# A change to a kernel

A Trainium2 kernel in raw Bass. Each change is traced through the code before it is run; then its result is given, and at the end why.

## The inputs

From the reference program:

~~~python
kernel_name = 'mk_gnn_ffn_d2_gnn_r16_f707b8'
~~~

The reference program's inputs, by name, type and shape:

~~~text
x: float32 [3125, 256]
src: int32 [100000]
dst: int32 [100000]
edge_attr_64: float32 [100000, 64]
L0_gnn_W1: float32 [320, 512]
L0_gnn_b1: float32 [512]
L0_gnn_W2: float32 [512, 256]
L0_gnn_b2: float32 [256]
L0_ffn_gate_w: float32 [256, 16]
L0_ffn_gate_b: float32 [16]
L0_ffn_w1: float32 [16, 256, 512]
L0_ffn_w2: float32 [16, 256, 512]
L0_ffn_w3: float32 [16, 512, 256]
L1_gnn_W: float32 [256, 256]
L1_gnn_b: float32 [256]
L1_ffn_attention_mask: float32 [8, 1, 1, 256]
L1_ffn_wr: float32 [256, 1]
L1_ffn_br: float32 [1]
L1_ffn_w1: float32 [256, 1024]
L1_ffn_b1: float32 [1024]
L1_ffn_w2: float32 [1024, 256]
L1_ffn_b2: float32 [256]
~~~

## The kernel

This version passes the check below. Parts that the changes do not touch are left out, as marked.

~~~python
from contextlib import ExitStack
import concourse.bass as bass
from concourse import mybir
ALU = mybir.AluOpType
ACT = mybir.ActivationFunctionType
AX = mybir.AxisListType
F32 = mybir.dt.float32
BF16 = mybir.dt.bfloat16
F16 = mybir.dt.float16
I32 = mybir.dt.int32
U32 = mybir.dt.uint32
STOP = 9
SPLIT, SC_PRE, SC_L0, SC_MLP, SC_GAP, SC_MOE = 1000, 20, 2, 18, 20, 8
N = 3125
NT = 25
D = 256
NE = 100000
E0 = 782
EL = NE - 127 * E0
EC = 784
GE = 1024
NG = 98
NQ = NG + NT - 1
LASTROW = (NE - GE) // 8
PADS = NG * GE - NE
RA = 8
NX = 16
HID = 512
NS = 64
SC = 1024
NV = 26
VW = NV * 128
NA = NT * 128 * VW
PADNODE = 4095
KEEP = 1561
LNEPS = 1e-5
class Token:
    def __init__(self, sem, val):
        self.sem, self.val = sem, val
class Queues:
    def __init__(self, sems):
        self.sems = sems
        self.count = {e: 0 for e in sems}
        self.todo = {e: [] for e in ("sp", "act", "pool", "dve", "pe")}
        self.dcount = {}
        self.last = {}
    def put(self, eng, fn, *after, sig=True, chain=None):
        if chain is None:
            chain = eng == "dve"
        after = [a for a in after if a is not None]
        if chain and self.count[eng]:
            after.append(Token(self.sems[eng], self.count[eng]))
        if sig:
            self.count[eng] += 1
        self.todo[eng].append((fn, after, (self.sems[eng], 1) if sig else None))
        return Token(self.sems[eng], self.count[eng])
    def ahead(self, eng, fn, *after):
        self.todo[eng].append((fn, list(after), None))
    def dma(self, eng, sem, fn, *after):
        after = [a for a in after if a is not None]
        self.dcount[sem.name] = self.dcount.get(sem.name, 0) + 16
        self.todo[eng].append((fn, after, (sem, 16)))
        self.last[sem.name] = Token(sem, self.dcount[sem.name])
        return self.last[sem.name]
    def dma_if(self, eng, flag, moves, *after):
        toks = []
        for sem, _ in moves:
# ... lines 68 to 70 left out
        def go(e):
            with e.If(flag(e)):
                for sem, start in moves:
                    start(e).then_inc(sem, 16)
            with e.Else():
                for sem, _ in moves:
                    e.sem_inc(sem, 16)
        self.todo[eng].append((go, [a for a in after if a is not None], None))
        return toks
    def landed(self):
        return list(self.last.values())
    def run(self, eng, e):
        seen = {}
        for fn, after, inc in self.todo[eng]:
            for t in after:
                if seen.get(t.sem.name, 0) < t.val:
                    e.wait_ge(t.sem, t.val)
                    seen[t.sem.name] = t.val
            ins = fn(e)
            if inc:
                ins.then_inc(*inc)
def program(nc, x, src, dst, attr, gW1, gb1, gW2, gb2, gate_w, gate_b, ew1, ew2, ew3,
            cW, cb, amask, wr, br, fw1, fb1, fw2, fb2, out):
    ctx = ExitStack()
    with ctx:
        def sb(name, shape, dt=F32):
            return ctx.enter_context(nc.sbuf_tensor(name, shape, dt))
        def sem(name):
            return ctx.enter_context(nc.semaphore(name))
        PS = [ctx.enter_context(nc.psum_tensor(f"ps{i}", [128, 512], F32)) for i in range(8)]
        q = Queues({e: sem("s_" + e) for e in ("act", "pool", "dve", "pe")})
        put, dma = q.put, q.dma
        def V(fn, *after, **k):
            return put("dve", fn, *after, **k)
        def A(fn, *after, **k):
            return put("act", fn, *after, **k)
        def P(fn, *after, **k):
            return put("pe", fn, *after, **k)
        def G(fn, *after, **k):
            return put("pool", fn, *after, **k)
        X = sb("X", [128, NT, D])
        XB = sb("XB", [128, NT, D])
        ident = sb("ident", [128, 128])
        iof = sb("iof", [128, 128])
        iop = sb("iop", [128, 1])
        tri = sb("tri", [128, 128])
        low = sb("low", [128, 128])
        ones = sb("ones", [128, 128])
# ... lines 119 to 123 left out
        b2g = sb("b2g", [128, D])
# ... lines 125 to 137 left out
        st6 = sb("st6", [128, NT, 6])
        mv = sb("mv", [128, NT, 2])
        rs = sb("rs", [128, NT])
        nm = sb("nm", [128, NT])
# ... lines 142 to 144 left out
        HB = 24512
        arena = sb("arena", [128, HB])
        epsc = sb("epsc", [128, 1])
        class Cut:
            def __init__(self, at=0):
                self.at = at
            def __call__(self, shape, dt=F32, parts=128):
# ... lines 152 to 162 left out
                if len(shape) == 2:
                    v = v.rearrange("p (a b) -> p a b", b=shape[1])
                elif len(shape) == 3:
                    v = v.rearrange("p (a b c) -> p a b c", b=shape[1], c=shape[2])
                return v
        xs_d = nc.dram_tensor("xs_scr", [NS * 128, D], F32).ap()
        ys_d = nc.dram_tensor("ys_scr", [NS * 128, D], F32).ap()
        yt_d = nc.dram_tensor("yt_scr", [NT * 128, D], F32).ap()
        a_d = nc.dram_tensor("a_scr", [NA], F16).ap()
        dp_d = nc.dram_tensor("dp_scr", [NG * GE], I32).ap()
        wt_d = nc.dram_tensor("wt_scr", [NT * 128], F32).ap()
        def bc(ap, axis, n):
            v = ap.unsqueeze(axis)
            shape = list(v.shape)
            shape[axis] = n
            return v.broadcast_to(shape)
        s_ld = [sem(f"s_ld{i}") for i in range(8)]
        ca = Cut()
        azero = ca([VW], F16)
        early = ca.at
        dsti, srci, vi, v2, s1, s2 = (ca([EC], I32) for _ in range(6))
        junk = ca([EC], BF16)
# ... lines 185 to 187 left out
        t_azm = G(lambda e: e.memset(azero, 0.0))
        def edges(s_, to, frm):
            k = V(lambda e: e.memset(to[:, EL:EC], PADNODE))
            dma("sp", s_, lambda e: e.dma_start(to[0:127, 0:E0], frm[0:127 * E0].rearrange("(p c) -> p c", c=E0)), k)
            return dma("sp", s_, lambda e: e.dma_start(to[127:128, 0:EL], frm[127 * E0:NE].rearrange("(p c) -> p c", c=EL)))
        t_dst = edges(s_ld[0], dsti, dst)
# ... lines 194 to 203 left out
        for t in range(NT):
            t_az = dma("sp", s_az, lambda e, t=t: e.dma_start(
                a_d[t * 128 * VW:(t + 1) * 128 * VW].rearrange("(p c) -> p c", c=VW), azero), t_azm)
        s_z = sem("s_z")
        azf = arena[:, 0:512]
        for i in range(32):
            t_zero = dma("sp", s_z, lambda e, i=i: e.dma_start(
                xs_d[i * 256:(i + 1) * 256, :].rearrange("(p r) d -> p (r d)", p=128), azf), t_azm)
        for i in range(5):
            t_zero = dma("sp", s_z, lambda e, i=i: e.dma_start(
                yt_d[i * 640:(i + 1) * 640, :].rearrange("(p r) d -> p (r d)", p=128), arena[:, 0:1280]), t_azm)
        t_xz = V(lambda e: e.memset(X[:, NT - 1, :], 0.0))
        t_edges = [t_dst, t_src]
        s_x = sem("s_x")
        dma("act", s_x, lambda e: e.dma_start(X[:, 0:NT - 1, :], x[0:(NT - 1) * 128, :].rearrange("(t p) d -> p t d", p=128)),
            *t_edges)
        t_x = dma("act", s_x, lambda e: e.dma_start(X[0:N - (NT - 1) * 128, NT - 1, :], x[(NT - 1) * 128:N, :]), t_xz)
        row = lambda v: v.rearrange("(a n) -> a n", a=1)
        dma("act", s_ld[2], lambda e: e.dma_start(w1a[:, :], gW1[0:64, :]))
# ... lines 223 to 227 left out
        t_w0 = dma("act", s_ld[2], lambda e: e.dma_start(gb[:, :], row(gate_b).broadcast_to([128, NX])))
# ... lines 229 to 234 left out
        t_w1 = dma("act", s_ld[3], lambda e: e.dma_start(fb2r[:, :], row(fb2).broadcast_to([128, D])))
        def iota(ap, pattern, base=0, cm=0):
            return G(lambda e: e.iota(ap, pattern=pattern, base=base, channel_multiplier=cm,
                                      allow_small_or_imprecise_dtypes=True))
# ... lines 239 to 241 left out
        ios = ca([NT - 1])
# ... lines 243 to 257 left out
        t_io = iota(io64[:, :], [[1, NS]])
        V(lambda e: e.memset(ones[:, :], 1.0))
        V(lambda e: e.memset(epsc[:, :], LNEPS))
        V(lambda e: e.tensor_scalar(ident[:, :], iof[:, :], iop[:, 0:1], None, ALU.is_equal), t_io)
        V(lambda e: e.tensor_scalar(tri[:, :], iof[:, :], iop[:, 0:1], None, ALU.is_gt))
        V(lambda e: e.tensor_scalar(low[:, :], iof[:, :], iop[:, 0:1], None, ALU.is_lt))
        t_cst = V(lambda e: e.tensor_scalar(padc[:, :], iop[:, :], float(N - (NT - 1) * 128), None, ALU.is_ge))
        cur = [keyA, keyB]
        v0 = sb("v0", [128, 1])
        slo = sb("slo", [128, EC], BF16)
        shi = sb("shi", [128, EC], BF16)
        acnt = sb("acnt", [128, EC], F16)
        vidx = sb("vidx", [128, NV], U32)
        def stage(kbit, jbit):
            a, b = cur
            j = 1 << jbit
            if kbit >= 10:
                va = a[:, :].rearrange("p (m two j) -> p m two j", two=2, j=j)
                vb = b[:, :].rearrange("p (m two j) -> p m two j", two=2, j=j)
                V(lambda e: e.tensor_tensor(vb[:, :, 0, :], va[:, :, 0, :], va[:, :, 1, :], ALU.min))
                V(lambda e: e.tensor_tensor(vb[:, :, 1, :], va[:, :, 0, :], va[:, :, 1, :], ALU.max), chain=False)
            else:
                k = 1 << kbit
                va = a[:, :].rearrange("p (g up m two j) -> p g up m two j", up=2, two=2, j=j, m=k // (2 * j))
                vb = b[:, :].rearrange("p (g up m two j) -> p g up m two j", up=2, two=2, j=j, m=k // (2 * j))
                ops = [(0, 0, ALU.min), (0, 1, ALU.max), (1, 0, ALU.max), (1, 1, ALU.min)]
                for i, (up, w, op) in enumerate(ops):
                    V(lambda e, up=up, w=w, op=op: e.tensor_tensor(
                        vb[:, :, up, :, w, :], va[:, :, up, :, 0, :], va[:, :, up, :, 1, :], op), chain=(i == 0))
            cur.reverse()
# ... lines 288 to 293 left out
        V(lambda e: e.tensor_scalar(vi, vi, 7, None, ALU.logical_shift_right))
        V(lambda e: e.scalar_tensor_tensor(key, s1, float(128 * VW), s2, ALU.mult, ALU.add))
        V(lambda e: e.scalar_tensor_tensor(key, v2, float(VW), key, ALU.mult, ALU.add))
        V(lambda e: e.scalar_tensor_tensor(key, vi, 128.0, key, ALU.mult, ALU.add))
        V(lambda e: e.tensor_tensor(v0[:, :], dsti[:, 0:1], iop[:, :], ALU.add), chain=False)
        V(lambda e: e.tensor_copy(slo[:, :], s2))
        t_sk = V(lambda e: e.tensor_copy(shi[:, :], s1))
        def sort_rows(a, b):
            for kbit in range(a, b):
                for jbit in range(kbit - 1, -1, -1):
                    stage(kbit, jbit)
        sort_rows(1, 10)
        cntp = ca([NT - 1])
        sta = ca([NT - 1])
        S = ca([NT])
        hq = ca([NQ])
# ... lines 310 to 314 left out
        qlast = ca([NT], I32)
        r1 = Cut(ca.at)([6, 512])
        Di = ca([GE], I32)
        Df = ca([GE])
        ca([1024])
        drel = ca([NQ, 8], BF16)
        tmp = ca([NQ])
        for h in range(1, NT):
            t = A(lambda e, h=h: e.activation(junk, dsti, ACT.Sign, bias=ios[:, h - 1:h], scale=2.0,
                                              accum_out=cntp[:, h - 1:h]), t_dst, t_io, chain=True)
        t = P(lambda e: e.matmul(PS[3][:, 0:NT - 1], ones[:, :], cntp, start=True, stop=True), t, t_cst)
        V(lambda e: e.tensor_scalar(sta, PS[3][:, 0:NT - 1], -0.5, 64.0 * EC, ALU.mult, ALU.add), t)
        fl = big.rearrange("p a b -> p (a b)")[:, 0:(NT - 1) * (NG - 1)].rearrange("p (a b) -> p a b", b=NG - 1)
        V(lambda e: e.tensor_tensor(fl, bc(sta, 2, NG - 1), bc(iog, 1, NT - 1), ALU.is_ge))
        V(lambda e: e.tensor_reduce(S[:, 1:NT], fl, AX.X, ALU.add))
        V(lambda e: e.memset(S[:, 0:1], 0.0))
        V(lambda e: e.tensor_tensor(S[:, 1:NT], S[:, 1:NT], ioh, ALU.add))
# ... lines 332 to 339 left out
        V(lambda e: e.tensor_reduce(hq, big, AX.X, ALU.add))
        V(lambda e: e.tensor_tensor(tmp, ioq, hq, ALU.subtract))
        t_goff = V(lambda e: e.tensor_scalar(goff, tmp, 128.0, float(LASTROW), ALU.mult, ALU.min))
        V(lambda e: e.tensor_tensor(keep[:, 1:NQ], hq[:, 1:NQ], hq[:, 0:NQ - 1], ALU.is_equal))
        V(lambda e: e.tensor_scalar(qlast[:, 0:NT - 1], S[:, 1:NT], -1.0, None, ALU.add))
        t_ql = V(lambda e: e.memset(qlast[:, NT - 1:NT], NQ - 1))
        sort_rows(10, 11)
        srt, same = cur
        V(lambda e: e.memset(same[:, 0:1], 0.0))
        V(lambda e: e.tensor_tensor(same[:, 1:EC + 1], srt[:, 1:EC + 1], srt[:, 0:EC], ALU.is_equal))
        V(lambda e: e.tensor_tensor_scan(acnt[:, :], same[:, 0:EC], ones[:, 0:1].broadcast_to([128, EC]), 0.0,
                                         ALU.mult, ALU.add))
        aidx = srt[:, 0:EC].bitcast(U32)
        t_idx = V(lambda e: e.scalar_tensor_tensor(aidx, same[:, 1:EC + 1], float(1 << 24), srt[:, 0:EC],
                                                   ALU.mult, ALU.add))
        s_A = [sem(f"s_A{i}") for i in range(4)]
        t_A = [None] * 4
        done = [0]
        def scatter(n):
            for c in range(done[0], min(done[0] + n, E0)):
                t_A[c % 4] = dma("pool", s_A[c % 4], lambda e, c=c: e.indirect_dma_start(
                    a_d.rearrange("(a b) -> a b", b=1), bass.IndirectOffsetOnAxis(ap=aidx[:, c:c + 1], axis=0),
                    acnt[:, c:c + 1], None, bounds_check=NA - 1, oob_is_err=False), t_idx, t_az)
            done[0] = min(done[0] + n, E0)
# ... lines 364 to 366 left out
        for hf in range(2):
            for r in range(4):
                t = P(lambda e, hf=hf, r=r: e.transpose(PS[4 + hf][:, r * NQ:(r + 1) * NQ], Dr[:, 4 * hf + r, :],
                                                        ident[0:NQ, 0:NQ]), t_Df)
            t_dr.append(V(lambda e, hf=hf: e.tensor_copy(
                drel[:, :, 4 * hf:4 * hf + 4], PS[4 + hf][:, 0:4 * NQ].rearrange("p (r q) -> p q r", q=NQ)), t))
        def ln_stats(t, *after):
            V(lambda e: e.bn_stats(st6[:, t, :], X[:, t, :]), *after)
            return V(lambda e: e.bn_aggr(mv[:, t, :], st6[:, t, :]))
        def ln_scale(a, b, after):
            k = A(lambda e: e.activation(rs[:, a:b], mv[:, a:b, 1], ACT.Sqrt, bias=epsc[:, 0:1]), after)
            V(lambda e: e.reciprocal(rs[:, a:b], rs[:, a:b]), k)
            return ln_shift(a, b)
        def ln_shift(a, b):
            return V(lambda e: e.scalar_tensor_tensor(nm[:, a:b], mv[:, a:b, 0], -1.0, rs[:, a:b], ALU.mult, ALU.mult))
        def ln_apply(t, dest, *after):
            return A(lambda e: e.activation(dest, X[:, t, :], ACT.Identity, bias=nm[:, t:t + 1], scale=rs[:, t:t + 1]),
                     *after)
        for t in range(NT):
            k = ln_stats(t, t_x)
        k = ln_scale(0, NT, k)
        t_xh0 = [ln_apply(t, XB[:, t, :], k) for t in range(NT)]
        ring = ca([RA, 512])
        DB = 6
        lo = ca([DB, 8, 65], BF16)
        oh = ca([DB, 128, 8], BF16)
        store = Cut(early)([NQ, 65])
        agg = sb("agg", [128, NT, 65])
        s_ring = [sem(f"s_ring{i}") for i in range(RA)]
# ... lines 396 to 403 left out
        def load_attr(k):
            def go(e):
                r = e.value_load(goff[0:1, k:k + 1], min_val=0, max_val=LASTROW)
                return e.dma_start(ring[:, k % RA, :], attr_v[bass.ds(r, 128), :])
            t_ld[k] = dma("sp", s_ring[k % RA], go, t_goff, t_mm.get(k - RA))
        def split_attr(k):
            s, a = k % DB, k % RA
            on = G if k // 2 % SPLIT == SPLIT - 1 else V
            t_r1[k] = on(lambda e: e.tensor_tensor(r1f[:, s:s + 2, :, :], ringf[:, a:a + 2, :, :], ringb[:, a:a + 2, :, :, 1],
                                                   ALU.subtract), t_ld[k], t_ld[k + 1], t_mm.get(k - DB + 1), *t_dr,
                          chain=False)
        qv = {}
        def note_last(h):
            def go(e):
                qv[h] = e.value_load(qlast[0:1, h:h + 1], min_val=0, max_val=NQ - 1)
            q.ahead("dve", go, t_ql)
# ... lines 420 to 423 left out
        def keep_sum(j):
            if j == 0:
                t_st[j] = V(lambda e: e.tensor_copy(store[:, 0, :], PS[0][:, 0:65]), t_mm[0])
            else:
                t_st[j] = V(lambda e: e.scalar_tensor_tensor(
                    store[:, j, :], store[:, j - 1, :], keep[:, j:j + 1], PS[j % 4][:, 0:65], ALU.mult, ALU.add), t_mm[j],
                    t_st[j - 1], chain=False)
# ... lines 431 to 456 left out
                keep_sum(k - 1)
        keep_sum(NQ - 2)
        keep_sum(NQ - 1)
        t_xb = [G(lambda e, t=t: e.tensor_tensor(X[:, t, :], X[:, t, :], b2g[:, :], ALU.add), t_xh0[t], t_w0)
                for t in range(NT)]
        V(lambda e: e.memset(agg[:, 0, 0:1], 0.0), t_az, t_zero)
        for h in range(NT):
            t_pk = V(lambda e, h=h: e.tensor_copy(agg[:, h, :], store[:, bass.ds(qv[h], 1), :].rearrange("p a b -> p (a b)")),
                     t_st[NQ - 1], chain=(h == 0))
        cn = sb("cn", [128, NT])
        V(lambda e: e.tensor_scalar(cn[:, :], agg[:, :, 64], 1.0, None, ALU.max))
        V(lambda e: e.reciprocal(cn[:, :], cn[:, :]))
        t_agg = V(lambda e: e.tensor_tensor(agg[:, :, 0:64], agg[:, :, 0:64], bc(cn[:, :], 2, 64), ALU.mult))
        t_l0 = t_agg
        ca = Cut()
        CT = ca([2, 3, 512])
        HT = ca([2, 4, 512])
# ... lines 474 to 479 left out
        mlp_end = ca.at
        groups = [list(range(a, min(a + 4, NT))) for a in range(0, NT, 4)]
        t_ct, t_ht, t_tp, t_hmm, t_omm, t_x1, t_xh1, t_lg = {}, {}, {}, {}, {}, {}, {}, {}
# ... lines 483 to 487 left out
            def count(c):
                for r in range(8):
                    t_d[c] = P(lambda e, c=c, r=r: e.matmul(
                        PS[7][:, 0:NT], ohl[:, c % 4, :, r], ohh[:, (c // 2) % 3, 8 * (c % 2) + r, :],
                        start=(c == 0 and r == 0), stop=(c == EC // 8 - 1 and r == 7)),
                        oh_tok[c], t_hh[c // 2], free.get(7), sig=(r == 7))
# ... lines 494 to 514 left out
        def step_bg(n):
            for _ in range(n):
                next(bg, None)
        free = {}
        def turned(bank, tiles, src_of, parts, *after):
            n = 128 * len(tiles)
            for j, t in enumerate(tiles):
                k = P(lambda e, j=j, t=t: e.transpose(PS[bank][0:parts, j * 128:(j + 1) * 128], src_of(t), ident[:, :]),
                      free.get(bank), *after, sig=(j == len(tiles) - 1))
            return k, n
# ... lines 525 to 540 left out
        def hidden(gi):
            g, s = groups[gi], gi % 2
            n = 128 * len(g)
            for c in range(4):
# ... lines 545 to 551 left out
                t_ht[(gi, c)] = A(lambda e, c=c, z=z: e.activation(HT[:, s, c, 0:n], z[:, 0:n], ACT.Relu,
                                                                   bias=b1g[:, c:c + 1]), k, t_omm.get(gi - 2))
                transposes(gi + 1, (c,) if c < 3 else ())
                if c % 2:
                    step_bg(1)
            t_hmm[gi] = k
        def output(gi):
            g, s = groups[gi], gi % 2
            for j, t in enumerate(g):
                z = PS[2 + 3 * (t % 2)][:, 0:256]
                for c in range(4):
                    k = P(lambda e, j=j, c=c, z=z: e.matmul(z, HT[:, s, c, j * 128:(j + 1) * 128], w2g[:, c, :],
                                                            start=(c == 0), stop=(c == 3)), t_ht[(gi, c)],
                          t_x1.get(t - 2), sig=(c == 3))
                t_x1[t] = V(lambda e, t=t, z=z: e.tensor_tensor(X[:, t, :], X[:, t, :], z, ALU.add), k, t_xb[t])
                kk = ln_stats(t)
                if j < 2:
                    gate_turn(gi - 1, j)
            if len(g) < 2:
                gate_turn(gi - 1, 1)
            t_omm[gi] = k
            kk = ln_scale(g[0], g[-1] + 1, kk)
            for t in g:
                t_xh1[t] = ln_apply(t, XB[:, t, :], t_tp[(gi, 2)], kk)
        def gate_turn(gi, c):
            if not 0 <= gi < len(groups):
                return
            g = groups[gi]
            k, n = turned(c, g, lambda t, c=c: XB[:, t, c * 128:(c + 1) * 128], 128, t_xh1[g[-1]])
            free[c] = t_lg[("c", gi, c)] = A(lambda e, c=c, n=n: e.activation(XT1[:, c, 0:n], PS[c][:, 0:n],
                                                                              ACT.Identity), k,
                                             t_lg.get(("m", gi - 1)), t_l0)
# ... lines 584 to 601 left out
        mlp_end = ca.at
        def two_best(gi):
            a, b = groups[gi][0], groups[gi][-1] + 1
            V(lambda e: e.tensor_reduce(sm[:, a:b], lg[:, a:b, :], AX.X, ALU.max))
            k = V(lambda e: e.tensor_tensor(ex[:, a:b, :], lg[:, a:b, :], bc(sm[:, a:b], 2, NX), ALU.subtract))
            k = A(lambda e: e.activation(ex[:, a:b, :], ex[:, a:b, :], ACT.Exp), k)
            V(lambda e: e.tensor_reduce(sm[:, a:b], ex[:, a:b, :], AX.X, ALU.add), k)
            V(lambda e: e.reciprocal(sm[:, a:b], sm[:, a:b]))
            V(lambda e: e.tensor_tensor(ex[:, a:b, :], ex[:, a:b, :], bc(sm[:, a:b], 2, NX), ALU.mult))
            for t in range(a, b):
                V(lambda e, t=t: e.max(mx[:, t, :], ex[:, t, :]), chain=(t == a))
            for t in range(a, b):
                V(lambda e, t=t: e.max_index(mi[:, t, :], mx[:, t, :], ex[:, t, :]), chain=(t == a))
        transposes(0, (0, 1, 2))
        for gi in range(len(groups) + 2):
# ... lines 617 to 629 left out
        s_out = sem("s_out")
        def finish(tok):
            dma("sp", s_out, lambda e: e.dma_start(out[0:(NT - 1) * 128, :].rearrange("(t p) d -> p t d", p=128),
                                                   X[:, 0:NT - 1, :]), tok)
            return dma("sp", s_out, lambda e: e.dma_start(out[(NT - 1) * 128:N, :], X[0:N - (NT - 1) * 128, NT - 1, :]), tok)
        def stages_after():
# ... lines 636 to 638 left out
            M = ca([NT * 2, NX])
# ... lines 640 to 705 left out
            NW = 3
            starts = [0, 22, 43]
            def sl(i):
                return starts[i % NW] + i // NW
# ... lines 710 to 727 left out
            def loads(i):
                s, m = i % NW, sl(i)
                def fresh(e):
                    return e.value_load(newx[0:1, m:m + 1], min_val=0, max_val=1)
                def w(v, W, n):
                    def go(e):
                        r = e.value_load(ei[0:1, m:m + 1], min_val=0, max_val=NX - 1)
                        return e.dma_start(W[:, s, :, :], v[:, bass.ds(r * n, n), :])
                    return go
                a, b = q.dma_if("sp", fresh, [(s_w[0][s], w(v1, W1, 2)), (s_w[1][s], w(v2, W2, 2))],
                                t_ei, t_slot, tB.get(i - NW))
                c, = q.dma_if("sp", fresh, [(s_w[2][s], w(v3, W3, 4))], tD.get(i - NW))
                t_wl[i] = (a, b, c)
            def load_x(i):
                t_xl[i] = dma("sp", s_xs[i % 4], lambda e: e.dma_start(xsb[:, i % 4, :], xs_d[sl(i) * 128:(sl(i) + 1) * 128, :]),
                              t_sc, tA.get(i - 4))
            def stA(i):
                for c in range(2):
                    tA[i] = P(lambda e, c=c: e.transpose(PS[4][:, c * 128:(c + 1) * 128],
                                                         xsb[:, i % 4, c * 128:(c + 1) * 128], ident[:, :]),
                              t_xl[i], tx.get(i - 1), sig=(c == 1))
                tx[i] = A(lambda e: e.activation(xT[:, i % 2, :], PS[4][:, 0:256], ACT.Identity), tA[i], tB.get(i - 2))
# ... lines 750 to 764 left out
            def stD(i):
                s = i % NW
                for c in range(4):
                    tD[i] = P(lambda e, c=c: e.matmul(PS[6][:, 0:256], hid[:, i % 2, c * 128:(c + 1) * 128], W3[:, s, c, :],
                                                      start=(c == 0), stop=(c == 3)), thid[i], t_wl[i][2],
                              tyb.get(i - 1), sig=(c == 3))
                tyb[i] = V(lambda e: e.tensor_copy(yb[:, i % 4, :], PS[6][:, 0:256]), tD[i], tst.get(i - 4))
                tst[i] = dma("sp", s_yb[i % 4], lambda e: e.dma_start(ys_d[sl(i) * 128:(sl(i) + 1) * 128, :], yb[:, i % 4, :]),
                             tyb[i])
            s_yb = [sem(f"s_yb{i}") for i in range(4)]
            for i in range(min(NW, NS)):
                loads(i)
            for i in range(4):
                load_x(i)
            stA(0)
            for i in range(NS + 1):
# ... lines 781 to 786 left out
                if i:
                    stD(i - 1)
                    if i - 1 + NW < NS:
                        loads(i - 1 + NW)
                scatter(SC_MOE)
            scatter(E0)
            ca = Cut(0)
            dv = ca([128])
            vrow = ca([128])
            vall = ca([NV])
            vc = ca([NV, 128], BF16)
            ca = Cut(0)
            CT2 = ca([2, 2, 512])
            yv = ca([NV, D])
            yr = ca([NV, D])
            yl = ca([NV, D], BF16)
            RG = 16
            gr = Cut(ca.at)([RG, D])
            NAB = 3
            ab = ca([NAB, VW], F16)
            cw = ca
            yhb = yv.bitcast(BF16).rearrange("p j (f two) -> p j f two", two=2)
            yrb = yr.bitcast(BF16).rearrange("p j (f two) -> p j f two", two=2)
            s_g = [sem(f"s_g{i}") for i in range(RG)]
            s_yt = [sem(f"s_yt{i}") for i in range(len(groups))]
            s_yv = [sem(f"s_yv{i}") for i in range(NV)]
            s_ab = [sem(f"s_ab{i}") for i in range(NAB)]
            t_g, t_c2, t_yt, t_yv, t_yr, t_yl, t_ab, t_ap, t_ev = ({} for _ in range(9))
            def fetch(a):
                t_g[a] = dma("pool", s_g[a % RG], lambda e: e.indirect_dma_start(
                    gr[:, a % RG, :], None, ys_d, bass.IndirectOffsetOnAxis(ap=gidx[:, a:a + 1], axis=0)),
                    tst[NS - 1], tst[NS - 2], tst[NS - 3], tst[NS - 4], t_c2.get(a - RG), tD[NS - 1])
            t_v = G(lambda e: e.iota(vall, pattern=[[128, NV]], base=0, channel_multiplier=1,
                                     allow_small_or_imprecise_dtypes=True), tD[NS - 1])
            for a in range(RG):
                fetch(a)
            k = V(lambda e: e.tensor_scalar(dv, ident[:, :], v0[:, 0:1], None, ALU.mult), tD[NS - 1])
            k = P(lambda e: e.matmul(PS[6][:, 0:128], ones[:, :], dv, start=True, stop=True), k, tyb[NS - 1])
            V(lambda e: e.tensor_copy(vrow, PS[6][:, 0:128]), k)
            V(lambda e: e.tensor_tensor(vc, bc(vall, 2, 128), bc(vrow, 1, NV), ALU.is_ge), t_v)
            V(lambda e: e.tensor_reduce(dv[:, 0:NV], vc, AX.X, ALU.add))
            V(lambda e: e.tensor_scalar(dv[:, 0:NV], dv[:, 0:NV], 1.0, None, ALU.max))
            V(lambda e: e.tensor_tensor(vall, vall, dv[:, 0:NV], ALU.subtract))
            t_vidx = V(lambda e: e.tensor_scalar(vidx[:, :], vall, 1.0, float(N - 1), ALU.add, ALU.min))
            def combine(gi):
                a, b = groups[gi][0], groups[gi][-1] + 1
                for t in range(a, b):
                    for j in range(2):
                        i = 2 * t + j
                        t_c2[i] = V(lambda e, t=t, j=j, i=i: e.scalar_tensor_tensor(
                            X[:, t, :], gr[:, i % RG, :], top[:, t, j:j + 1], X[:, t, :], ALU.mult, ALU.add), t_g[i])
                        if i + RG < NT * 2:
                            fetch(i + RG)
                    kk = ln_stats(t)
                k = A(lambda e: e.activation(rs[:, a:b], mv[:, a:b, 1], ACT.Sqrt, bias=epsc[:, 0:1]), kk)
                V(lambda e: e.reciprocal(rs[:, a:b], rs[:, a:b]), k)
                V(lambda e: e.tensor_tensor(rs[:, a:b], rs[:, a:b], dinv[:, a:b], ALU.mult), sorted_tok["dinv"])
                kx = ln_shift(a, b)
                for t in range(a, b):
                    kk = ln_apply(t, XB[:, t, :], t_sc, kx)
                    t_yt[gi] = dma("sp", s_yt[gi], lambda e, t=t: e.dma_start(yt_d[t * 128:(t + 1) * 128, :], XB[:, t, :]), kk)
            v_of = [[j for j in range(NV) if min(j, NT - 1) in g] for g in groups]
            def rows(gi):
                for j in v_of[gi]:
                    t_yv[j] = dma("pool", s_yv[j], lambda e, j=j: e.indirect_dma_start(
                        yv[:, j, :], None, yt_d, bass.IndirectOffsetOnAxis(ap=vidx[:, j:j + 1], axis=0)),
                        t_yt[gi], t_yt.get(gi - 1), t_vidx)
            def split_rows(gi):
                for j in v_of[gi]:
                    t_yr[j] = V(lambda e, j=j: e.tensor_tensor(yr[:, j, :], yv[:, j, :], yhb[:, j, :, 1], ALU.subtract), t_yv[j])
                    t_yl[j] = V(lambda e, j=j: e.tensor_tensor(yl[:, j, :], yr[:, j, :], yrb[:, j, :, 1], ALU.subtract))
            for gi in range(len(groups) + 3):
                if gi < len(groups):
                    combine(gi)
                if 2 <= gi < len(groups) + 2:
                    rows(gi - 2)
                if gi > 2:
                    split_rows(gi - 3)
            def load_a(t):
                t_ab[t] = dma("sp", s_ab[t % NAB], lambda e: e.dma_start(
                    ab[:, t % NAB, :], a_d[t * 128 * VW:(t + 1) * 128 * VW].rearrange("(p c) -> p c", c=VW)),
                    *t_A, t_c2[NT * 2 - 1], t_ap.get(t - NAB))
            def apply(t):
                z = PS[5 + t % 2][:, 0:256]
                for j in range(NV):
                    lhs = ab[:, t % NAB, j * 128:(j + 1) * 128]
                    for i, (rhs, tok) in enumerate(((yhb[:, j, :, 1], t_yv[j]), (yrb[:, j, :, 1], t_yr[j]),
                                                    (yl[:, j, :], t_yl[j]))):
                        last_ = j == NV - 1 and i == 2
                        t_ap[t] = P(lambda e, lhs=lhs, rhs=rhs, z=z, i=i, j=j, last_=last_: e.matmul(
                            z, lhs, rhs, start=(i + j == 0), stop=last_), t_ab[t], tok, t_ev.get(t - 2), sig=last_)
                t_ev[t] = V(lambda e: e.tensor_tensor(XB[:, t, :], XB[:, t, :], z, ALU.add), t_ap[t], t_yt[t // 4])
                if t + NAB < NT:
                    load_a(t + NAB)
            for t in range(NAB):
                load_a(t)
            ca = Cut(2048)
            XT3 = ca([2, 2, 512])
            HT3 = ca([8, 512])
# ... lines 886 to 922 left out
            def turn3(gi):
                g, s = groups[gi], gi % 2
                n = 128 * len(g)
                for c in range(2):
                    for j, t in enumerate(g):
                        kk = P(lambda e, c=c, j=j, t=t: e.transpose(PS[c][:, j * 128:(j + 1) * 128],
                                                                    XB[:, t, c * 128:(c + 1) * 128], ident[:, :]),
                               t_k3[gi], t_c1[(len(groups) - 1, c)], t_xt.get((gi - 1, c)), sig=(j == len(g) - 1))
                    t_xt[(gi, c)] = A(lambda e, c=c: e.activation(XT3[:, s, c, 0:n], PS[c][:, 0:n], ACT.Identity), kk,
                                      t_hm.get(gi - 2))
# ... lines 933 to 981 left out
            def rank(t):
                if t:
                    V(lambda e: e.tensor_scalar(junk2[:, 0:t * 128], wrf[:, 0:t * 128], wm[:, t:t + 1], 0.0, ALU.is_ge, ALU.add,
                                                accum_out=ra[:, 0, t:t + 1]), k)
                V(lambda e: e.tensor_scalar(junk2[:, t * 128:NT * 128], wrf[:, t * 128:NT * 128], wm[:, t:t + 1], 0.0,
                                            ALU.is_gt, ALU.add, accum_out=ra[:, 1, t:t + 1]), k)
                V(lambda e: e.scalar_tensor_tensor(junk2[:, 0:128], wrow[:, t, :], wm[:, t:t + 1], low[:, :], ALU.is_equal,
                                                   ALU.mult, accum_out=ra[:, 2, t:t + 1]))
# ... lines 990 to 992 left out
            def settle(gi):
                g = groups[gi]
                for t in g:
                    kk = V(lambda e, t=t: e.scalar_tensor_tensor(X[:, t, :], XB[:, t, :], wsel[:, t:t + 1], X[:, t, :],
                                                                 ALU.mult, ALU.add), t_k3[gi])
                full = [t for t in g if t < NT - 1]
                if full:
                    dma("sp", s_out, lambda e: e.dma_start(
                        out[full[0] * 128:(full[-1] + 1) * 128, :].rearrange("(t p) d -> p t d", p=128),
                        X[:, full[0]:full[-1] + 1, :]), kk)
                if NT - 1 in g:
                    dma("sp", s_out, lambda e: e.dma_start(out[(NT - 1) * 128:N, :], X[0:N - (NT - 1) * 128, NT - 1, :]), kk)
# ... lines 1005 to 1024 left out
        def _(e):
            q.run("sp", e)
            for t in q.landed():
                e.wait_ge(t.sem, t.val)
        @block.gpsimd
        def _(e):
            q.run("pool", e)
        @block.scalar
        def _(e):
            q.run("act", e)
        @block.vector
        def _(e):
            q.run("dve", e)
        @block.tensor
        def _(e):
            q.run("pe", e)
_INS = ["x", "src", "dst", "edge_attr_64", "L0_gnn_W1", "L0_gnn_b1", "L0_gnn_W2", "L0_gnn_b2", "L0_ffn_gate_w",
        "L0_ffn_gate_b", "L0_ffn_w1", "L0_ffn_w2", "L0_ffn_w3", "L1_gnn_W", "L1_gnn_b", "L1_ffn_attention_mask",
        "L1_ffn_wr", "L1_ffn_br", "L1_ffn_w1", "L1_ffn_b1", "L1_ffn_w2", "L1_ffn_b2"]
_OUTS = [((3125, 256), "float32")]
def kernel(**inputs):
# ... lines 1046 to 1051 left out
    for name in _INS:
        a = _np.ascontiguousarray(inputs[name])
        arrays[f"in_{name}_dram"] = a
        args.append(nc.dram_tensor(f"in_{name}_dram", a.shape, _mybir.dt.from_np(a.dtype), kind="ExternalInput").ap())
    for i, (shape, dtype) in enumerate(_OUTS):
        args.append(nc.dram_tensor(f"out_{i}_dram", shape, _mybir.dt.from_np(_np.dtype(dtype)), kind="ExternalOutput").ap())
# ... lines 1058 to 1061 left out
~~~

## The check

Each version is built for the chip and then run in the instruction-level simulator with its race detector on. The run must end, and the outputs must be finite and agree with the reference within bounds. A version can fail by a data race, a semaphore race, a deadlock, NaN or inf, wrong values, a read of memory that it has not written, or a refusal by the build. The simulator fills memory that was never written with NaN and refuses most reads of bytes that still belong to an earlier tile. The race detector takes semaphore waits and drains, with what follows from them, as order. Queue order serves between TensorE's matmuls and transposes, except in the row-tile case below; on another engine it does not order a compute instruction's write after an earlier compute instruction's read, whatever the distance. It also counts as data races, when nothing orders them, two engines on one PSUM bank and 32-partition quadrant, reads included; two matmuls from different row tiles of one tiling mode into one bank and quadrant; and two Pool instructions in which different Q7 cores both read or both write the same 16 partitions, the cores being counted from each operand's start partition. A wait on an engine's compute instruction covers its earlier compute instructions. Most reads of SBUF or PSUM bytes last written under another tensor's name are refused, padding included.

## Change 1, to the kernel above

~~~diff
--- before.py
+++ after.py
@@ -32,6 +32,7 @@
 VW = NV * 128
 NA = NT * 128 * VW
 PADNODE = 4095
+YS = 1024.0
 KEEP = 1561
 LNEPS = 1e-5
 class Token:
@@ -167,7 +168,6 @@
                 return v
         xs_d = nc.dram_tensor("xs_scr", [NS * 128, D], F32).ap()
         ys_d = nc.dram_tensor("ys_scr", [NS * 128, D], F32).ap()
-        yt_d = nc.dram_tensor("yt_scr", [NT * 128, D], F32).ap()
         a_d = nc.dram_tensor("a_scr", [NA], F16).ap()
         dp_d = nc.dram_tensor("dp_scr", [NG * GE], I32).ap()
         wt_d = nc.dram_tensor("wt_scr", [NT * 128], F32).ap()
@@ -209,9 +209,6 @@
         for i in range(32):
             t_zero = dma("sp", s_z, lambda e, i=i: e.dma_start(
                 xs_d[i * 256:(i + 1) * 256, :].rearrange("(p r) d -> p (r d)", p=128), azf), t_azm)
-        for i in range(5):
-            t_zero = dma("sp", s_z, lambda e, i=i: e.dma_start(
-                yt_d[i * 640:(i + 1) * 640, :].rearrange("(p r) d -> p (r d)", p=128), arena[:, 0:1280]), t_azm)
         t_xz = V(lambda e: e.memset(X[:, NT - 1, :], 0.0))
         t_edges = [t_dst, t_src]
         s_x = sem("s_x")
@@ -262,12 +259,23 @@
         V(lambda e: e.tensor_scalar(tri[:, :], iof[:, :], iop[:, 0:1], None, ALU.is_gt))
         V(lambda e: e.tensor_scalar(low[:, :], iof[:, :], iop[:, 0:1], None, ALU.is_lt))
         t_cst = V(lambda e: e.tensor_scalar(padc[:, :], iop[:, :], float(N - (NT - 1) * 128), None, ALU.is_ge))
+        def ln_stats(t, *after):
+            V(lambda e: e.bn_stats(st6[:, t, :], X[:, t, :]), *after)
+            return V(lambda e: e.bn_aggr(mv[:, t, :], st6[:, t, :]))
+        def ln_scale(a, b, after):
+            k = A(lambda e: e.activation(rs[:, a:b], mv[:, a:b, 1], ACT.Sqrt, bias=epsc[:, 0:1]), after)
+            V(lambda e: e.reciprocal(rs[:, a:b], rs[:, a:b]), k)
+            return ln_shift(a, b)
+        def ln_shift(a, b):
+            return V(lambda e: e.scalar_tensor_tensor(nm[:, a:b], mv[:, a:b, 0], -1.0, rs[:, a:b], ALU.mult, ALU.mult))
+        def ln_apply(t, dest, *after):
+            return A(lambda e: e.activation(dest, X[:, t, :], ACT.Identity, bias=nm[:, t:t + 1], scale=rs[:, t:t + 1]),
+                     *after)
         cur = [keyA, keyB]
         v0 = sb("v0", [128, 1])
         slo = sb("slo", [128, EC], BF16)
         shi = sb("shi", [128, EC], BF16)
         acnt = sb("acnt", [128, EC], F16)
-        vidx = sb("vidx", [128, NV], U32)
         def stage(kbit, jbit):
             a, b = cur
             j = 1 << jbit
@@ -298,12 +306,21 @@
         V(lambda e: e.tensor_tensor(v0[:, :], dsti[:, 0:1], iop[:, :], ALU.add), chain=False)
         V(lambda e: e.tensor_copy(slo[:, :], s2))
         t_sk = V(lambda e: e.tensor_copy(shi[:, :], s1))
+        cntp = ca([NT - 1])
+        for h in range(1, NT):
+            t_cnt = A(lambda e, h=h: e.activation(junk, dsti, ACT.Sign, bias=ios[:, h - 1:h], scale=2.0,
+                                              accum_out=cntp[:, h - 1:h]), t_dst, t_io, chain=True)
+        t_s1 = [A(lambda e, t=t: e.activation(XB[:, t, :], X[:, t, :], ACT.Identity, scale=1.0 / D,
+                                              accum_out=mv[:, t, 0:1]), t_x) for t in range(NT)]
         def sort_rows(a, b):
             for kbit in range(a, b):
                 for jbit in range(kbit - 1, -1, -1):
                     stage(kbit, jbit)
-        sort_rows(1, 10)
-        cntp = ca([NT - 1])
+        sort_rows(1, 9)
+        k = V(lambda e: e.tensor_scalar(nm[:, :], mv[:, :, 0], -1.0, None, ALU.mult), t_s1[NT - 1])
+        t_s2 = [A(lambda e, t=t: e.activation(XB[:, t, :], X[:, t, :], ACT.Square, bias=nm[:, t:t + 1],
+                                              accum_out=mv[:, t, 1:2]), k, t_s1[t]) for t in range(NT)]
+        sort_rows(9, 10)
         sta = ca([NT - 1])
         S = ca([NT])
         hq = ca([NQ])
@@ -319,10 +336,7 @@
         ca([1024])
         drel = ca([NQ, 8], BF16)
         tmp = ca([NQ])
-        for h in range(1, NT):
-            t = A(lambda e, h=h: e.activation(junk, dsti, ACT.Sign, bias=ios[:, h - 1:h], scale=2.0,
-                                              accum_out=cntp[:, h - 1:h]), t_dst, t_io, chain=True)
-        t = P(lambda e: e.matmul(PS[3][:, 0:NT - 1], ones[:, :], cntp, start=True, stop=True), t, t_cst)
+        t = P(lambda e: e.matmul(PS[3][:, 0:NT - 1], ones[:, :], cntp, start=True, stop=True), t_cnt, t_cst)
         V(lambda e: e.tensor_scalar(sta, PS[3][:, 0:NT - 1], -0.5, 64.0 * EC, ALU.mult, ALU.add), t)
         fl = big.rearrange("p a b -> p (a b)")[:, 0:(NT - 1) * (NG - 1)].rearrange("p (a b) -> p a b", b=NG - 1)
         V(lambda e: e.tensor_tensor(fl, bc(sta, 2, NG - 1), bc(iog, 1, NT - 1), ALU.is_ge))
@@ -344,6 +358,10 @@
         V(lambda e: e.tensor_scalar(qlast[:, 0:NT - 1], S[:, 1:NT], -1.0, None, ALU.add))
         t_ql = V(lambda e: e.memset(qlast[:, NT - 1:NT], NQ - 1))
         sort_rows(10, 11)
+        k = A(lambda e: e.activation(rs[:, :], mv[:, :, 1], ACT.Sqrt, bias=epsc[:, 0:1], scale=1.0 / D), t_s2[NT - 1])
+        V(lambda e: e.reciprocal(rs[:, :], rs[:, :]), k)
+        k = V(lambda e: e.tensor_tensor(nm[:, :], nm[:, :], rs[:, :], ALU.mult))
+        t_xh0 = [ln_apply(t, XB[:, t, :], k) for t in range(NT)]
         srt, same = cur
         V(lambda e: e.memset(same[:, 0:1], 0.0))
         V(lambda e: e.tensor_tensor(same[:, 1:EC + 1], srt[:, 1:EC + 1], srt[:, 0:EC], ALU.is_equal))
@@ -370,22 +388,6 @@
                                                         ident[0:NQ, 0:NQ]), t_Df)
             t_dr.append(V(lambda e, hf=hf: e.tensor_copy(
                 drel[:, :, 4 * hf:4 * hf + 4], PS[4 + hf][:, 0:4 * NQ].rearrange("p (r q) -> p q r", q=NQ)), t))
-        def ln_stats(t, *after):
-            V(lambda e: e.bn_stats(st6[:, t, :], X[:, t, :]), *after)
-            return V(lambda e: e.bn_aggr(mv[:, t, :], st6[:, t, :]))
-        def ln_scale(a, b, after):
-            k = A(lambda e: e.activation(rs[:, a:b], mv[:, a:b, 1], ACT.Sqrt, bias=epsc[:, 0:1]), after)
-            V(lambda e: e.reciprocal(rs[:, a:b], rs[:, a:b]), k)
-            return ln_shift(a, b)
-        def ln_shift(a, b):
-            return V(lambda e: e.scalar_tensor_tensor(nm[:, a:b], mv[:, a:b, 0], -1.0, rs[:, a:b], ALU.mult, ALU.mult))
-        def ln_apply(t, dest, *after):
-            return A(lambda e: e.activation(dest, X[:, t, :], ACT.Identity, bias=nm[:, t:t + 1], scale=rs[:, t:t + 1]),
-                     *after)
-        for t in range(NT):
-            k = ln_stats(t, t_x)
-        k = ln_scale(0, NT, k)
-        t_xh0 = [ln_apply(t, XB[:, t, :], k) for t in range(NT)]
         ring = ca([RA, 512])
         DB = 6
         lo = ca([DB, 8, 65], BF16)
@@ -457,8 +459,7 @@
                 keep_sum(k - 1)
         keep_sum(NQ - 2)
         keep_sum(NQ - 1)
-        t_xb = [G(lambda e, t=t: e.tensor_tensor(X[:, t, :], X[:, t, :], b2g[:, :], ALU.add), t_xh0[t], t_w0)
-                for t in range(NT)]
+        t_xb = {}
         V(lambda e: e.memset(agg[:, 0, 0:1], 0.0), t_az, t_zero)
         for h in range(NT):
             t_pk = V(lambda e, h=h: e.tensor_copy(agg[:, h, :], store[:, bass.ds(qv[h], 1), :].rearrange("p a b -> p (a b)")),
@@ -557,6 +558,8 @@
             t_hmm[gi] = k
         def output(gi):
             g, s = groups[gi], gi % 2
+            for t in g:
+                t_xb[t] = V(lambda e, t=t: e.tensor_tensor(X[:, t, :], X[:, t, :], b2g[:, :], ALU.add), t_xh0[t], t_w0)
             for j, t in enumerate(g):
                 z = PS[2 + 3 * (t % 2)][:, 0:256]
                 for c in range(4):
@@ -772,6 +775,37 @@
                 tst[i] = dma("sp", s_yb[i % 4], lambda e: e.dma_start(ys_d[sl(i) * 128:(sl(i) + 1) * 128, :], yb[:, i % 4, :]),
                              tyb[i])
             s_yb = [sem(f"s_yb{i}") for i in range(4)]
+            SEL = HB - 270 - NV * 128
+            assert mlp_end + 3 * 2048 + 1024 <= SEL
+            ca = Cut(SEL)
+            sel = ca([NV * 2, 128], F16)
+            vall = ca([NV])
+            dv = ca([128])
+            vc = Cut(SEL)([NV, 128], BF16)
+            t_v = G(lambda e: e.iota(vall, pattern=[[128, NV]], base=0, channel_multiplier=1,
+                                     allow_small_or_imprecise_dtypes=True), t_slot)
+            k = V(lambda e: e.tensor_scalar(dv, ident[:, :], v0[:, 0:1], None, ALU.mult), t_slot)
+            k = P(lambda e: e.matmul(PS[5][:, 0:128], ones[:, :], dv, start=True, stop=True), k, t_x1[NT - 1])
+            V(lambda e: e.tensor_tensor(vc, bc(vall, 2, 128), bc(PS[5][:, 0:128], 1, NV), ALU.is_ge), t_v, k)
+            V(lambda e: e.tensor_reduce(dv[:, 0:NV], vc, AX.X, ALU.add))
+            V(lambda e: e.tensor_scalar(dv[:, 0:NV], dv[:, 0:NV], 1.0, None, ALU.max))
+            V(lambda e: e.tensor_tensor(vall, vall, dv[:, 0:NV], ALU.subtract))
+            V(lambda e: e.tensor_scalar(vall, vall, 1.0, float(N - 1), ALU.add, ALU.min))
+            t_dg, t_dr2, t_sel = {}, {}, {}
+            def pick_rows(i):
+                j = i - 4
+                if 0 <= j < NV:
+                    t_dg[j] = V(lambda e, j=j: e.tensor_scalar(dv, ident[:, :], vall[:, j:j + 1], None, ALU.mult), t_dr2.get(j - 1))
+                j -= 1
+                if 0 <= j < NV:
+                    t_dr2[j] = P(lambda e, j=j: e.matmul(PS[5 + 2 * (j % 2)][:, 0:128], ones[:, :], dv, start=True, stop=True),
+                                 t_dg[j], t_sel.get(j - 2), t_cw)
+                j -= 1
+                if 0 <= j < NV:
+                    for o in range(2):
+                        t_sel[j] = V(lambda e, j=j, o=o: e.tensor_scalar(
+                            sel[:, 2 * j + o, :], PS[5 + 2 * (j % 2)][:, 0:128], 128.0 * (j - o), iop[:, 0:1],
+                            ALU.subtract, ALU.is_equal), t_dr2[j])
             for i in range(min(NW, NS)):
                 loads(i)
             for i in range(4):
@@ -788,46 +822,29 @@
                     stD(i - 1)
                     if i - 1 + NW < NS:
                         loads(i - 1 + NW)
+                pick_rows(i)
                 scatter(SC_MOE)
             scatter(E0)
             ca = Cut(0)
-            dv = ca([128])
-            vrow = ca([128])
-            vall = ca([NV])
-            vc = ca([NV, 128], BF16)
-            ca = Cut(0)
             CT2 = ca([2, 2, 512])
-            yv = ca([NV, D])
-            yr = ca([NV, D])
-            yl = ca([NV, D], BF16)
+            yv = ca([NV, 512], F16)
             RG = 16
             gr = Cut(ca.at)([RG, D])
             NAB = 3
             ab = ca([NAB, VW], F16)
-            cw = ca
-            yhb = yv.bitcast(BF16).rearrange("p j (f two) -> p j f two", two=2)
-            yrb = yr.bitcast(BF16).rearrange("p j (f two) -> p j f two", two=2)
+            cw = Cut(ca.at)
+            ca(([818]))
+            yhl = ca([NT, 512], F16)
+            assert ca.at <= SEL
             s_g = [sem(f"s_g{i}") for i in range(RG)]
-            s_yt = [sem(f"s_yt{i}") for i in range(len(groups))]
-            s_yv = [sem(f"s_yv{i}") for i in range(NV)]
             s_ab = [sem(f"s_ab{i}") for i in range(NAB)]
-            t_g, t_c2, t_yt, t_yv, t_yr, t_yl, t_ab, t_ap, t_ev = ({} for _ in range(9))
+            t_g, t_c2, t_yh, t_yl, t_yz, t_yv, t_ab, t_ap, t_ev = ({} for _ in range(9))
             def fetch(a):
                 t_g[a] = dma("pool", s_g[a % RG], lambda e: e.indirect_dma_start(
                     gr[:, a % RG, :], None, ys_d, bass.IndirectOffsetOnAxis(ap=gidx[:, a:a + 1], axis=0)),
                     tst[NS - 1], tst[NS - 2], tst[NS - 3], tst[NS - 4], t_c2.get(a - RG), tD[NS - 1])
-            t_v = G(lambda e: e.iota(vall, pattern=[[128, NV]], base=0, channel_multiplier=1,
-                                     allow_small_or_imprecise_dtypes=True), tD[NS - 1])
             for a in range(RG):
                 fetch(a)
-            k = V(lambda e: e.tensor_scalar(dv, ident[:, :], v0[:, 0:1], None, ALU.mult), tD[NS - 1])
-            k = P(lambda e: e.matmul(PS[6][:, 0:128], ones[:, :], dv, start=True, stop=True), k, tyb[NS - 1])
-            V(lambda e: e.tensor_copy(vrow, PS[6][:, 0:128]), k)
-            V(lambda e: e.tensor_tensor(vc, bc(vall, 2, 128), bc(vrow, 1, NV), ALU.is_ge), t_v)
-            V(lambda e: e.tensor_reduce(dv[:, 0:NV], vc, AX.X, ALU.add))
-            V(lambda e: e.tensor_scalar(dv[:, 0:NV], dv[:, 0:NV], 1.0, None, ALU.max))
-            V(lambda e: e.tensor_tensor(vall, vall, dv[:, 0:NV], ALU.subtract))
-            t_vidx = V(lambda e: e.tensor_scalar(vidx[:, :], vall, 1.0, float(N - 1), ALU.add, ALU.min))
             def combine(gi):
                 a, b = groups[gi][0], groups[gi][-1] + 1
                 for t in range(a, b):
@@ -844,24 +861,28 @@
                 kx = ln_shift(a, b)
                 for t in range(a, b):
                     kk = ln_apply(t, XB[:, t, :], t_sc, kx)
-                    t_yt[gi] = dma("sp", s_yt[gi], lambda e, t=t: e.dma_start(yt_d[t * 128:(t + 1) * 128, :], XB[:, t, :]), kk)
+                    t_yh[t] = A(lambda e, t=t: e.activation(yhl[:, t, 0:256], XB[:, t, :], ACT.Identity, scale=YS), kk, tD[NS - 1],
+                                chain=True)
+                    t_yl[t] = V(lambda e, t=t: e.scalar_tensor_tensor(yhl[:, t, 256:512], XB[:, t, :], YS, yhl[:, t, 0:256],
+                                                                      ALU.mult, ALU.subtract), t_yh[t])
+            def rows(j):
+                z = PS[3 + j % 2]
+                src_ = [o for o in range(2) if 0 <= j - o < NT]
+                for o in src_:
+                    t_yz[j] = P(lambda e, o=o: e.matmul(z[:, :], sel[:, 2 * j + o, :], yhl[:, j - o, :], start=(o == src_[0]),
+                                                        stop=(o == src_[-1])), t_sel[j], t_yl[j - o], t_yv.get(j - 2),
+                                tyb[NS - 1], sig=(o == src_[-1]))
+                if j % 2:
+                    t_yv[j] = A(lambda e: e.activation(yv[:, j, :], z[:, :], ACT.Identity), t_yz[j], tD[NS - 1])
+                else:
+                    t_yv[j] = V(lambda e: e.tensor_copy(yv[:, j, :], z[:, :]), t_yz[j], tD[NS - 1])
             v_of = [[j for j in range(NV) if min(j, NT - 1) in g] for g in groups]
-            def rows(gi):
-                for j in v_of[gi]:
-                    t_yv[j] = dma("pool", s_yv[j], lambda e, j=j: e.indirect_dma_start(
-                        yv[:, j, :], None, yt_d, bass.IndirectOffsetOnAxis(ap=vidx[:, j:j + 1], axis=0)),
-                        t_yt[gi], t_yt.get(gi - 1), t_vidx)
-            def split_rows(gi):
-                for j in v_of[gi]:
-                    t_yr[j] = V(lambda e, j=j: e.tensor_tensor(yr[:, j, :], yv[:, j, :], yhb[:, j, :, 1], ALU.subtract), t_yv[j])
-                    t_yl[j] = V(lambda e, j=j: e.tensor_tensor(yl[:, j, :], yr[:, j, :], yrb[:, j, :, 1], ALU.subtract))
-            for gi in range(len(groups) + 3):
+            for gi in range(len(groups) + 1):
                 if gi < len(groups):
                     combine(gi)
-                if 2 <= gi < len(groups) + 2:
-                    rows(gi - 2)
-                if gi > 2:
-                    split_rows(gi - 3)
+                if gi:
+                    for j in v_of[gi - 1]:
+                        rows(j)
             def load_a(t):
                 t_ab[t] = dma("sp", s_ab[t % NAB], lambda e: e.dma_start(
                     ab[:, t % NAB, :], a_d[t * 128 * VW:(t + 1) * 128 * VW].rearrange("(p c) -> p c", c=VW)),
@@ -870,12 +891,13 @@
                 z = PS[5 + t % 2][:, 0:256]
                 for j in range(NV):
                     lhs = ab[:, t % NAB, j * 128:(j + 1) * 128]
-                    for i, (rhs, tok) in enumerate(((yhb[:, j, :, 1], t_yv[j]), (yrb[:, j, :, 1], t_yr[j]),
-                                                    (yl[:, j, :], t_yl[j]))):
-                        last_ = j == NV - 1 and i == 2
-                        t_ap[t] = P(lambda e, lhs=lhs, rhs=rhs, z=z, i=i, j=j, last_=last_: e.matmul(
-                            z, lhs, rhs, start=(i + j == 0), stop=last_), t_ab[t], tok, t_ev.get(t - 2), sig=last_)
-                t_ev[t] = V(lambda e: e.tensor_tensor(XB[:, t, :], XB[:, t, :], z, ALU.add), t_ap[t], t_yt[t // 4])
+                    for i in range(2):
+                        last_ = j == NV - 1 and i == 1
+                        t_ap[t] = P(lambda e, lhs=lhs, z=z, i=i, j=j, last_=last_: e.matmul(
+                            z, lhs, yv[:, j, i * 256:(i + 1) * 256], start=(i + j == 0), stop=last_), t_ab[t], t_yv[j],
+                            t_ev.get(t - 2), sig=last_)
+                t_ev[t] = V(lambda e: e.scalar_tensor_tensor(XB[:, t, :], z, 1.0 / YS, XB[:, t, :], ALU.mult, ALU.add), t_ap[t],
+                            t_yl[t])
                 if t + NAB < NT:
                     load_a(t + NAB)
             for t in range(NAB):
~~~

### Trace

1. Hunks in order.
- `YS = 1024.0` added.
- `yt_d` and its five zeroing DMAs on `s_z` removed; `t_zero` is now the last `xs_d` DMA.
- `ln_*` helpers moved up; `vidx` removed.
- Sign loop (`junk`, `cntp`, chain=True) moved before the sort. New ACT ops `t_s1` and `t_s2` write `XB` and `mv`; a DVE op writes `nm`; `sort_rows(1,10)` is split.
- Sqrt, reciprocal, `nm*rs` and `t_xh0` follow `sort_rows(10,11)`; the old bn_stats block goes.
- `t_xb` moves from Pool to DVE inside `output`.
- New block at `SEL`: `sel`, `vall`, `dv`, `vc`, PS[5], `pick_rows` on PS[5]/PS[7].
- Late arena recut: `yv` F16, `yhl`, `cw`; `s_yt`, `s_yv` removed.
- `combine` writes `yhl`; `rows(j)` uses PS[3]/PS[4]; `apply` uses two matmuls per j and a 1/YS scale.

2. Wait mechanics. `put` chains DVE by default; ACT, PE and Pool wait only on named tokens. `run` skips a wait already met by a higher value on that semaphore. A wait on an engine's compute instruction covers its earlier compute instructions, so ACT's own wait on an ACT token also orders its later instructions after that token's instruction and all earlier ones.

3. Early ACT queue. Order: DMA starts (X, waiting `t_edges`, `t_xz`), 24 Sign ops, 25 `t_s1`, 25 `t_s2`, Sqrt, later `t_xh0`.
- `t_s1[t]` reads `X` after `t_x` (both DMAs on `s_x`, value 32). Each writes its own `XB[:, t]` and `mv[:, t, 0]`, disjoint from `junk`.
- `nm = -mv[:,:,0]` waits `t_s1[NT - 1]`.
- `t_s2[t]` rewrites `XB[:, t]`: ordered by `t_s1[t]` and by `k`.
- Sqrt reads `mv[:,:,1]` after `t_s2[NT - 1]`. It reads `epsc`, whose memset precedes `k` on the DVE chain that `t_s2` waited on.
- Does `nm*rs` overwrite `nm` under `t_s2`'s bias read? The reciprocal waits the Sqrt, which waited `t_s2[24]`; the chain carries it.
- `t_xh0` waits that `k`, so its `XB` write follows `t_s2`.
Values: sum(x/256) is the mean; Square of (x − mean) summed, then scale 1/256 plus eps under Sqrt, gives the same statistics as before.

4. Deadlock in this region? DVE stalls at `nm` until `t_s1[24]`; ACT needs `t_dst`, `t_io`, `t_x`, which of DVE's work need early memsets only. `t_cnt` feeds the PS[3] matmul with `t_cst`. No cycle. `cntp` is allocated at the same cut position as before, since `sort_rows` allocates nothing.

5. `t_xb` on DVE waits `t_xh0[t]` (ACT's read of `X[:, t]`) and `t_w0`; `t_x1[t]` follows by chain and token. Removing the Pool ops drops the Pool waits on `t_xh0` and `t_w0`; later Pool work is DMAs and the iota, each with its own tokens.

6. Space at SEL. 24512 − 270 − 3328 = 20914. `sel` is 52×128 F16 = 3328 words, to 24242; `vall` 26, `dv` 128, to 24396 ≤ 24512. `vc` (1664 words) aliases the start of `sel`; its last read is the DVE reduce, and `sel` writes come later on the same chain. Late cut: CT2 2048, `yv` 6656 → 8704, `ab` 4992 → 13696, +818 → 14514, `yhl` 6400 → 20914, equal to SEL, so `ca.at <= SEL` holds. `gr` spans 8704–12800 inside `ab`, and `load_a` still waits `t_c2[49]`. The first assert needs `mlp_end` and the expert buffers' extent, and the +818 needs the users of `cw`; those lines are left out.

7. Setup block. The iota and the `dv` write wait `t_slot` (defined in left-out lines, used by the passing `loads`). The PS[5] matmul waits `k` and `t_x1[NT - 1]`; output's tile 23 used PS[5], read by `t_x1[23]`, covered. The `vc` compare has one PSUM input and waits `t_v` and the matmul. The write `dv[:, 0:NV]` over the matmul's operand is behind that wait. Bank users in lines 636–705 are left out; `k` carries `t_slot` and the DVE chain.

8. `pick_rows(i)`, i = 0..64. i=4: `t_dg[0]`. i=5: `t_dg[1]` is put first, with `t_dr2.get(j - 1)` = `t_dr2.get(0)`. When is `t_dr2[0]` assigned? In the second block of the same call: j becomes 0 after `j -= 1`. So at the moment `t_dg[1]` is put, `t_dr2` is empty and `.get(0)` is None, filtered out by `put`.
The same holds every trip: at i=15, `t_dg[11]` asks for `t_dr2[10]`, created a few lines later; at i=29, `t_dg[25]` asks for `t_dr2[24]`, likewise absent.

9. Follow it. `dv` is one buffer. `t_dr2[0]` on PE reads `dv` after `t_dg[0]`, `t_cw`. `t_dg[1]` on DVE writes `dv`. Does any other wait order them?
- Write after read: DVE would need a PE token at or after `t_dr2[0]` before `t_dg[1]`. `t_dr2[0]` is queued after `t_dg[1]` is put, so no token existing then covers it. DVE's latest PE waits are `tD[4]` and the like.
- Read after write: PE's `t_dr2[0]` waits only `t_dg[0]`, `t_sel.get(-2)` = None and `t_cw`. Earlier PE instructions wait on tokens put before `t_dg[1]`.
Neither direction is ordered: a DVE write and a PE read of the same 128 words of `dv`, on every schedule. The Trainium skill's page "Trainium Architecture — The Big Picture" states that engines synchronize only through semaphores and that unsynchronised access to the same memory is a hazard. If the write lands first, row set 0 is built from `vall[:, 1]`, so the values are wrong as well.

10. Banks in `pick_rows`. j even PS[5], j odd PS[7]; `t_sel.get(j - 2)` exists (put at i−1) and guards the reuse. `t_sel[j]` waits `t_dr2[j]`, put one trip earlier. stA uses PS[4], stD PS[6]; stB's banks are left out.

11. `combine` and `rows`. `t_yh` is chained on ACT after `ln_apply` and waits `tD[63]`; `t_yl` waits `t_yh`. `rows(j)` waits `t_sel[j]`, `t_yl[j - o]`, `t_yv.get(j - 2)`; j=0 uses o=0 only, j=25 o=1 only, reading `yhl[:, 24]`. DVE evacuates PS[3], ACT PS[4], so no bank is shared. Output is 512 fp32, one bank. Normalised values times `dinv` times 1024 stay under 16·1024 if `dinv` ≤ 1, inside F16 range. `t_ev[t]` rewrites `XB[:, t]` after `t_yl[t]`, which follows ACT's read.

12. Weighing. The two asserts and the new operands show no refusal in printed lines, though the first assert rests on an unseen `mlp_end`. The certain fault is step 9: `t_dg[j]` waits on `t_dr2.get(j - 1)` before that entry exists, leaving `dv` shared between DVE and PE with no order from i=5 on. The detector should report it during the expert loop, before outputs are compared; wrong values rank second. The forecast is a data race on `dv`.

Verdict before the run: it fails with a data race (chance of passing: 2 in 100).

### Result

The version failed with a data race.

~~~text
RaceCondition: Single-core race (core 0)
WRITE(arena) without proper synchronization with prior op READ(arena) which is PE instruction #4220, but this WRITE is only synchronized with PE instructions through #4219.
Prior Instruction I-19754 :  PE Matmult wait:S[s_dve]>=1013 out=[dt.float32@ps5_set:[[512, 128], [1, 128]]] in=[dt.float32@arena_set+24268:[[24512, 128], [1, 128]], dt.float32@ones_set:[[128, 128], [1, 128]]] start_tensor_calc=True stop_tensor_calc=True tile_size=(128, 128) tile_position=(0, 0)  update:S[s_pe]++1
Current Instruction I-13348 : DVE TensorScalarPtr wait:S[s_dve]>=1015 out=[dt.float32@arena_set+24268:[[24512, 128], [1, 128]]] in=[dt.float32@ident_set:[[128, 128], [1, 128]], dt.float32@arena_set+24243:[[24512, 128], [1, 1]]] op0=AluOpType.mult reverse0=False op1=AluOpType.bypass reverse1=False apply_transpose=False is_tensor_scalar_addr=False is_scalar_tensor_tensor=False is_tensor_tensor_scan=False negate_second_output=False  update:S[s_dve]++1
~~~

## Trying a fix

Steps 8 and 9 found this. The WRITE of `arena_set+24268`, scaled by word 24243, is `t_dg[1]` on `dv` with `vall[:, 1:2]`; PE #4220 is `t_dr2[0]`. Queueing `t_dr2` before `t_dg` gives `.get(j - 1)` its token; a second `dv` would pass HB.

~~~diff
--- before.py
+++ after.py
@@ -794,8 +794,5 @@
             t_dg, t_dr2, t_sel = {}, {}, {}
             def pick_rows(i):
-                j = i - 4
-                if 0 <= j < NV:
-                    t_dg[j] = V(lambda e, j=j: e.tensor_scalar(dv, ident[:, :], vall[:, j:j + 1], None, ALU.mult), t_dr2.get(j - 1))
-                j -= 1
+                j = i - 5
                 if 0 <= j < NV:
                     t_dr2[j] = P(lambda e, j=j: e.matmul(PS[5 + 2 * (j % 2)][:, 0:128], ones[:, :], dv, start=True, stop=True),
@@ -807,4 +804,7 @@
                             sel[:, 2 * j + o, :], PS[5 + 2 * (j % 2)][:, 0:128], 128.0 * (j - o), iop[:, 0:1],
                             ALU.subtract, ALU.is_equal), t_dr2[j])
+                j += 2
+                if 0 <= j < NV:
+                    t_dg[j] = V(lambda e, j=j: e.tensor_scalar(dv, ident[:, :], vall[:, j:j + 1], None, ALU.mult), t_dr2.get(j - 1))
             for i in range(min(NW, NS)):
                 loads(i)
~~~

At i=5 `t_dr2[0]` is queued first and needs only `t_dg[0]` from i=4; `t_dg[1]` then waits for it. Each later trip repeats this, and `t_sel` still reads the previous trip's bank before its reuse. Every token belongs to an instruction queued earlier, so no cycle arises, and the last selection still falls at i=31. No space changes. The risk lies in left-out users of PS[5], PS[7] and `cw`, which the first race may have hidden. Chance of passing: 87 in 100.

The patched version passed the check.

The run bears out steps 8 and 9: with only `pick_rows` reordered, the race on `dv` is gone and no second fault shows. The patched version was not run on a chip. The patch cures the fault and keeps the change whole; it gives up the unordered overlap of `t_dg[j]` with `t_dr2[j - 1]`. The forecast's "needs only `t_dg[0]`" is too narrow, as `t_dr2[0]` also waits for `t_cw`. Its risk over left-out bank users did not show.

## Why change 1 failed

The rule comes from the code: `put` drops a None, so a token orders something only if it exists when `put` runs, and a `.get` on a later entry adds no wait.

Before the change `dv` was filled for one matmul, and the `vrow` copy waited for that matmul before `dv[:, 0:NV]` was rewritten. The change made `dv` a buffer rewritten on each trip, with the reader of one trip queued after the next writer.

A chip is exposed too (not run): the Trainium skill's "Trainium Architecture — The Big Picture" says engines synchronize only through semaphores, so a late matmul could read `vall[:, 1]`'s values and `sel` would pick wrong rows.

The trace in hindsight. The forecast was right, and steps 8 and 9 decided it. Step 6's sums recount. Resting on left-out lines or a guess: step 5 ("later Pool work is DMAs and the iota"), step 6's first assert, step 7 (`t_slot`, bank users), step 10 (stB's banks), step 11 (`dinv` ≤ 1). The build went through, so both asserts hold. The patched version changes only `pick_rows` and passed, which settles the other doubts for the simulator.

To carry over. When a pipelined loop takes its waits from a token dictionary with `.get`, check for each stage that the entry is assigned before the call that asks for it, except on the first trips, where there is nothing to wait for, since a missing one vanishes silently. For a single buffer that one engine rewrites each trip and another reads, with waits made from such tokens, the reader of trip j − 1 must be queued before the writer of trip j, and that writer must wait for it or for something ordered after it.
